# A change to a kernel

A Trainium2 kernel in raw Bass. Each change is traced through the code before it is run; then its result is given, and at the end why.

## The inputs

From the reference program:

~~~python
kernel_name = 'mk_flamingo_gated_d1_seqx_r4_4faa87'
~~~

The reference program's inputs, by name, type and shape:

~~~text
x: float32 [8, 512, 256]
ctx_1024: float32 [8, 512, 256]
g_xattn: float32 [1]
g_ffn: float32 [1]
L0_xattn_wq: float32 [256, 256]
L0_xattn_bq: float32 [256]
L0_xattn_wk: float32 [256, 256]
L0_xattn_bk: float32 [256]
L0_xattn_wv: float32 [256, 256]
L0_xattn_bv: float32 [256]
L0_xattn_wo: float32 [256, 256]
L0_xattn_bo: float32 [256]
L0_xattn_pos_bias: float32 [512, 512]
L0_xattn_gamma: float32 [256]
L0_xattn_beta: float32 [256]
L0_xattn_w1: float32 [256, 1024]
L0_xattn_b1: float32 [1024]
L0_xattn_w2: float32 [1024, 256]
L0_xattn_b2: float32 [256]
L0_ffn_W_r: float32 [256, 256]
L0_ffn_W_k: float32 [256, 256]
L0_ffn_W_v: float32 [256, 256]
L0_ffn_mu_r: float32 [256]
L0_ffn_mu_k: float32 [256]
~~~

## The kernel

This version passes the check below. Parts that the changes do not touch are left out, as marked.

~~~python
from contextlib import ExitStack
import concourse.bass as bass
from concourse import mybir
F32 = mybir.dt.float32
F32R = mybir.dt.float32r
ALU = mybir.AluOpType
ACT = mybir.ActivationFunctionType
AX_X = mybir.AxisListType.X
P = 128
BATCH = 8
T = 512
D = 256
H = 1024
BAND = 64
EPS = 1e-5
TT = T // P
DC = D // P
HC = H // P
NQ = HC // 2
PAIR = 1024
HD = 6
WIN = 2 * P
FAR = 64 + TT
FIN_DVE = 3
FIRST_DVE = 2
NU = 8
C_BQ, C_BK, C_BV, C_GAMMA, C_BETA, C_MUR, C_MUK, C_B1 = range(0, 8 * DC, DC)
C_GX = C_B1 + HC
C_GF = C_GX + 1
NVEC = C_GF + 1
def window(j):
    return min(max(j * P - BAND, 0), T - WIN)
def flamingo_gated_block(nc, A_x, A_ctx, A_vec, A_rows, A_far, A_pos, A_wk, A_wq, A_wv, A_wo,
                         A_w1, A_w2, A_fk, A_fr, A_fv, out):
    ctx = ExitStack()
    with ctx:
        def sb(name, cols, dt=F32):
            return ctx.enter_context(nc.sbuf_tensor(name, [P, cols], dt))[:, :]
        def sem(name):
            return ctx.enter_context(nc.semaphore(name))
        ident = sb("ident", P)
        vec = sb("vec", NVEC)
        half_bq = sb("half_bq", DC)
        gates = sb("gates", 3)
        gamma_t = sb("gamma_t", D)
        beta_t = sb("beta_t", D)
        bo_rows = sb("bo_rows", D)
        gamma_rows = sb("gamma_rows", D)
        bias_rows = sb("bias_rows", D)
        minus_half, minus_one, eps_col = sb("minus_half", TT), sb("minus_one", TT), sb("eps_col", TT)
        unit_cols = [PAIR] * (NU - 1) + [DC * D]
        w_hi = [sb(f"w_hi{u}", unit_cols[u], F32R) for u in range(NU)]
        w_lo = [sb(f"w_lo{u}", unit_cols[u], F32R) for u in range(NU)]
        ew_hi = sb("ew_hi", TT * WIN, F32R)
# ... lines 55 to 66 left out
        y = sb("y", DC * T)
        ek_t = y
        gate_q = sb("gate_q", DC * T)
        ek_hi, ek_lo = sb("ek_hi", TT * D, F32R), sb("ek_lo", TT * D, F32R)
        y_hi, y_lo = ek_hi, ek_lo
        ev_hi, ev_lo = sb("ev_hi", TT * D, F32R), sb("ev_lo", TT * D, F32R)
        sq_hi, sq_lo = ev_hi, ev_lo
        res = sb("res", TT * D)
        val = res
        a_t = sb("a_t", DC * T)
        a_rows = [sb(f"a_rows{p}", TT * D) for p in range(2)]
        a_hi, a_lo = sb("a_hi", DC * T, F32R), sb("a_lo", DC * T, F32R)
        hid = [sb(f"hid{r}", PAIR) for r in range(2)]
        hid_hi = [sb(f"hid_hi{r}", PAIR, F32R) for r in range(2)]
        hid_lo = [sb(f"hid_lo{r}", PAIR, F32R) for r in range(2)]
        x_beta = sb("x_beta", TT * D)
        x1 = sb("x1", TT * D)
        xn_t = sb("xn_t", DC * (T + 1))
        x_in = sb("x_in", TT * D)
# ... lines 86 to 90 left out
        stage = [hid[0], hid[1], x1, out_sb]
        UNIT_STAGE = [0, 1, 0, 1, 2, 3, 2, 3]
        KINDS = ("head", "mid", "ff", "fin")
# ... lines 94 to 101 left out
        ps = ctx.enter_context(nc.psum_tensor("ps", [P, 4 * PAIR], F32))
        def bank(pair, b=0, n=512):
            o = pair * PAIR + 512 * b
            return ps[:, o:o + n]
        def pair(k):
            return ps[:, k * PAIR:(k + 1) * PAIR]
# ... lines 108 to 116 left out
        unit_landed = [sem(f"unit_landed{u}") for u in range(NU)]
        pos_landed = [sem(f"pos_landed{u}") for u in range(2)]
        ident_set, const_set, dve_const, act_const = sem("ident_set"), sem("const_set"), sem("dve_const"), sem("act_const")
        w_hi_done, w_lo_done = sem("w_hi_done"), sem("w_lo_done")
# ... lines 121 to 132 left out
        k_done, kmax_done, kshift_done, kbias_done = sem("k_done"), sem("kmax_done"), sem("kshift_done"), sem("kbias_done")
        ek_done, v_done, q_done, val_done, tanh_q_done, gate_q_done = (sem("ek_done"), sem("v_done"), sem("q_done"),
                                                                     sem("val_done"), sem("tanh_q_done"), sem("gate_q_done"))
        ek_turned, ek_hi_done, ek_lo_done = sem("ek_turned"), sem("ek_hi_done"), sem("ek_lo_done")
        ev_done, ev_hi_done, ev_lo_done = sem("ev_done"), sem("ev_hi_done"), sem("ev_lo_done")
        den_done, num_done, recip_done, ratio_done = sem("den_done"), sem("num_done"), sem("recip_done"), sem("ratio_done")
        y_done, y_hi_done, y_lo_done = sem("y_done"), sem("y_hi_done"), sem("y_lo_done")
        wo_half_done, fv_half_done = sem("wo_half_done"), sem("fv_half_done")
        res_half_done, emb_half_done = sem("res_half_done"), sem("emb_half_done")
        wo_done, res_done, mid_turned = sem("wo_done"), sem("res_done"), sem("mid_turned")
        a_done, a_hi_done, a_lo_done = sem("a_done"), sem("a_hi_done"), sem("a_lo_done")
        w1_done, relu_dve_done, relu_act_done = sem("w1_done"), sem("relu_dve_done"), sem("relu_act_done")
        hid_hi_done, hid_lo_done, w2_done, ff_half_done = (sem("hid_hi_done"), sem("hid_lo_done"), sem("w2_done"),
                                                           sem("ff_half_done"))
        x_beta_done, scaled_done, x1_done = sem("x_beta_done"), sem("scaled_done"), sem("x1_done")
        fin_turned, xn_t_done, delta_done = sem("fin_turned"), sem("xn_t_done"), sem("delta_done")
        xk_done, xr_done = sem("xk_done"), sem("xr_done")
        xk_hi_done, xk_lo_done, xr_hi_done, xr_lo_done = (sem("xk_hi_done"), sem("xk_lo_done"), sem("xr_hi_done"),
                                                              sem("xr_lo_done"))
        fk_done, fr_done, fv_done = sem("fk_done"), sem("fr_done"), sem("fv_done")
# ... lines 153 to 155 left out
        def after(eng, s, count):
            if not isinstance(count, int) or count > 0:
                eng.wait_ge(s, count)
        def most(count, top):
            return min(count, top) if isinstance(count, int) else count
        def has(n):
            return not isinstance(n, int) or 0 <= n < BATCH
        def f32(ap):
            return ap.bitcast(F32)
        def tile(ap, a, n=D):
            return ap[:, a * n:(a + 1) * n]
        def low(eng, dst, src, hi, ready, count, done):
            eng.wait_ge(ready, count)
            eng.tensor_tensor(dst, src, f32(hi), ALU.subtract).then_inc(done, 1)
        def hidden_low(eng, n, q):
            low(eng, hid_lo[q % 2], hid[q % 2], hid_hi[q % 2], hid_hi_done, NQ * n + q + 1, hid_lo_done)
        def xk_low(eng, n):
            low(eng, xk_lo, xk, xk_hi, xk_hi_done, DC * (n + 1), xk_lo_done)
        def xr_low(eng, n):
            low(eng, xr_lo, xr_of(n), xr_hi, xr_hi_done, n + 1, xr_lo_done)
        def y_low(eng, n):
            low(eng, y_lo, y, y_hi, y_hi_done, n + 1, y_lo_done)
        def sq_low(eng, n):
            low(eng, sq_lo, xk, sq_hi, sq_hi_done, n + 1, sq_lo_done)
        def make_emb(eng, n, p):
            eng.wait_ge(ctx_landed, 16 * (n + 1))
            eng.wait_ge(norm_done["head"], TT * (n + 1))
            eng.tensor_tensor(emb[p], norm, emb[p], ALU.add).then_inc(emb_done, 1)
        def is_last(n):
            return isinstance(n, int) and n == BATCH - 1
        def delta_buf(n):
            return x_beta if is_last(n) else out_sb
        def delta_of(eng, n, chunks=range(DC)):
            if is_last(n):
                eng.wait_ge(x1_done, TT * BATCH)
            else:
                after(eng, out_stored, 16 * n)
            for c in chunks:
                o = c * (T + 1)
                eng.wait_ge(xn_t_done, DC * n + c + 1)
                eng.tensor_tensor(tile(delta_buf(n), c, T), xn_t[:, o + 1:o + 1 + T], xn_t[:, o:o + T],
                                  ALU.subtract).then_inc(delta_done, 1)
        def key_pair(n):
            return 1 if is_last(n) else 0
        def xr_of(n):
            return gate_q if is_last(n) else xr
        def out_of(n):
            return xr_of(n) if is_last(n) else out_sb
        def x1_of(n):
            return emb[BATCH % 2] if is_last(n) else x1
        def run_steps(eng, step):
            step(0, 0)
            step(1, 1)
            with eng.Fori(1, 3) as i:
                step(2 * i, 0)
                step(2 * i + 1, 1)
            for n in range(BATCH - 2, BATCH):
                step(n, n % 2)
        def ew_window(j):
            return bank(2 + j // 2, j % 2)[:, window(j):window(j) + WIN]
        HP = [0, 2, 0, 1]
        block = ctx.enter_context(nc.Block())
        def rows_of(a, n):
            return a.rearrange("b (a p) d -> p b a d", p=P)[:, bass.ds(n, 1)]
        SQUARES = {0: (A_wk, A_wq), 1: (A_wv, A_wo), 6: (A_fk, A_fr), 7: (A_fv,)}
        def load_unit(eng, u):
            dst = stage[UNIT_STAGE[u]]
            if u in SQUARES:
                for k, a in enumerate(SQUARES[u]):
                    eng.dma_start(dst[:, 512 * k:512 * (k + 1)].rearrange("p (c n) -> p c n", c=DC),
                                  a.rearrange("(c p) n -> p c n", p=P)).then_inc(unit_landed[u], 16)
            elif u < 4:
                eng.dma_start(dst, A_w1[(u - 2) * P:(u - 1) * P, :]).then_inc(unit_landed[u], 16)
            else:
                eng.dma_start(dst.rearrange("p (c n) -> p c n", c=4),
                              A_w2.rearrange("(c p) n -> p c n", p=P)[:, 4 * (u - 4):4 * (u - 3)]
                              ).then_inc(unit_landed[u], 16)
        def unit_count(u):
            return 16 * (len(SQUARES[u]) if u in SQUARES else 1)
        @block.sync
        def _(sp):
            def batch_dma(sb_tile, dram, n):
                return sb_tile.rearrange("p (b a d) -> p b a d", b=1, a=TT), rows_of(dram, n)
            def load_x(n):
                if has(n - 4) and not (isinstance(n, int) and n < 4):
                    sp.wait_ge(sq_lo_done, n - 3)
                after(sp, norm_done["head"], TT * n)
                sp.dma_start(*batch_dma(x_in, A_x, n)).then_inc(x_landed, 16)
            def load_ctx(n, p):
                after(sp, res_done, n - 1)
                after(sp, emb_done, n)
                sp.dma_start(*batch_dma(emb[p], A_ctx, n)).then_inc(ctx_landed, 16)
            def load_again(n):
                after(sp, x1_done, TT * n)
                sp.dma_start(*batch_dma(x_beta, A_x, n)).then_inc(again_landed, 16)
            def store(n):
                sp.wait_ge(out_done, n + 1)
                sp.dma_start(rows_of(out, n), out_sb.rearrange("p (b a d) -> p b a d", b=1, a=TT)).then_inc(out_stored, 16)
# ... lines 254 to 304 left out
            def with_row(dst, src, row, op, done):
                r = row.rearrange("p (o d) -> p o d", o=1).to_broadcast([P, TT, D])
                pool.tensor_tensor(dst.rearrange("p (a d) -> p a d", a=TT), src.rearrange("p (a d) -> p a d", a=TT), r, op
                                   ).then_inc(done, 1)
            def add_row(ap, row, done):
                with_row(ap, ap, row, ALU.add, done)
            def scale_a(n, p):
                pool.wait_ge(norm_done["mid"], TT * (n + 1))
                after(pool, ff_sum_done, DC * (n - 1))
                with_row(a_rows[p], norm, gamma_rows, ALU.mult, a_scaled_done)
            def finish_a(n, p):
                pool.wait_ge(a_scaled_done, n + 1)
                add_row(a_rows[p], bias_rows, a_rows_done)
            def emb_plus_bo(n, p):
                pool.wait_ge(emb_turned, n + 1)
                pool.wait_ge(rows_landed, 16 * 5)
                add_row(emb[p], bo_rows, emb_bo_done)
            def x_plus_beta(n):
                pool.wait_ge(dve_const, 3)
                pool.wait_ge(again_landed, 16 * (n + 1))
                add_row(x_beta, beta_t, x_beta_done)
            def ev_low(n):
                low(pool, ev_lo, val, ev_hi, ev_hi_done, n + 1, ev_lo_done)
# ... lines 328 to 391 left out
        def _(dve):
# ... lines 393 to 405 left out
            def head_stats(n):
                dve.wait_ge(x_landed, 16 * (n + 1))
                row_stats("head", n, x_in)
            def emb_low(n):
                dve.wait_ge(emb_hi_done, n + 1)
                dve.tensor_tensor(emb_lo, pair(0), f32(emb_hi), ALU.subtract).then_inc(emb_lo_done, 1)
            def key_max(n, src=1):
                dve.wait_ge(k_done, n + 1)
                after(dve, kshift_done, n)
                dve.tensor_reduce(kmax, pair(src).rearrange("p (c t) -> p c t", c=DC), AX_X, ALU.max).then_inc(kmax_done, 1)
                dve.wait_ge(kmax_done, n + 1)
                after(dve, kbias_done, n)
                dve.tensor_tensor(kshift, kmax, vec[:, C_BK:C_BK + DC], ALU.add).then_inc(kshift_done, 1)
                dve.wait_ge(kshift_done, n + 1)
                after(dve, ek_done, DC * n)
                dve.tensor_tensor(kbias, vec[:, C_BK:C_BK + DC], kshift, ALU.subtract).then_inc(kbias_done, 1)
            def pos_max(u):
                dve.wait_ge(pos_masked, 2 * u + 2)
                dve.tensor_reduce(pos_nmax[:, 2 * u:2 * u + 2], stage[2 + u].rearrange("p (a j) -> p a j", a=2), AX_X,
                                  ALU.max, negate=True).then_inc(pos_max_done, 1)
            def keep_values(n, src=1):
                dve.wait_ge(v_done, n + 1)
                after(dve, scaled_done, TT * (n - 1))
                after(dve, norm_done["mid"], TT * n)
                dve.tensor_copy(val, pair(src)).then_inc(val_done, 1)
            def sum_keys(n):
                after(dve, ek_rows_done, n)
                for c in range(DC):
                    dve.wait_ge(ek_done, DC * n + c + 1)
                    dve.tensor_reduce(tile(ek_sums, c, TT), tile(ek_t, c, T).rearrange("p (j t) -> p j t", j=TT), AX_X,
                                      ALU.add).then_inc(ek_summed, 1)
                dve.wait_ge(ek_summed, DC * (n + 1))
                after(dve, sums_done, 2 * n)
                dve.tensor_copy(ek_rows.rearrange("p (c k r) -> p c k r", c=DC, k=3)[:, :, :, 0:TT],
                                ek_sums.rearrange("p (c k j) -> p c k j", c=DC, k=1).to_broadcast([P, DC, 3, TT])
                                ).then_inc(ek_rows_done, 1)
            def keys_low(n):
                dve.wait_ge(ek_hi_done, n + 1)
                dve.tensor_tensor(ek_lo, pair(0), f32(ek_hi), ALU.subtract).then_inc(ek_lo_done, 1)
            def weigh_values(n):
                dve.wait_ge(val_done, n + 1)
                dve.tensor_tensor(val, pair(0), val, ALU.mult).then_inc(ev_done, 1)
            def unit_low(u):
                dve.wait_ge(w_hi_done, u + 1)
                n = unit_cols[u]
                dve.tensor_tensor(w_lo[u][:, :n], stage[UNIT_STAGE[u]][:, :n], f32(w_hi[u])[:, :n],
                                  ALU.subtract).then_inc(w_lo_done, 1)
            def sums_low(n, part):
                dve.wait_ge(sums_hi_done, 2 * n + part + 1)
                src = sums if part == 1 else bank(2, 0, D)
                dve.tensor_tensor(sums_r[64:FAR], src[64:FAR], f32(sums_r)[64:FAR], ALU.subtract).then_inc(sums_lo_done, 1)
            def recip(n, c):
                dve.wait_ge(den_done, DC * n + c + 1)
                if c == 0:
                    dve.wait_ge(ek_turned, n + 1)
                dve.reciprocal(tile(y, c, T), bank(1, c)).then_inc(recip_done, 1)
            def make_y(n):
                for c in range(DC):
                    dve.wait_ge(num_done, DC * n + c + 1)
                    dve.wait_ge(recip_done, DC * n + c + 1)
                    dve.tensor_tensor(tile(y, c, T), bank(2, c), tile(y, c, T), ALU.mult).then_inc(ratio_done, 1)
                dve.wait_ge(gate_q_done, n + 1)
                for c in range(DC):
                    dve.wait_ge(ratio_done, DC * n + c + 1)
                    dve.scalar_tensor_tensor(out=tile(y, c, T), in0=tile(y, c, T), scalar=vec[:, C_BV + c:C_BV + c + 1],
                                             in1=tile(gate_q, c, T), op0=ALU.add, op1=ALU.mult).then_inc(y_done, 1)
            def scale_ff(n):
                dve.wait_ge(mv_done["ff"], TT * (n + 1))
                if x1_of(n) is x1:
                    after(dve, out_done, n)
                else:
                    dve.wait_ge(res_done, n)
                for a in range(TT):
                    dve.scalar_tensor_tensor(out=tile(x1_of(n), a), in0=tile(res, a), scalar=mv["ff"][:, 2 * a:2 * a + 1],
                                             in1=gamma_t, op0=ALU.subtract, op1=ALU.mult).then_inc(scaled_done, 1)
            def finish_x1(n):
                dve.wait_ge(rs_done["ff"], n + 1)
                dve.wait_ge(x_beta_done, n + 1)
                for a in range(TT):
                    dve.wait_ge(scaled_done, TT * n + a + 1)
                    dve.scalar_tensor_tensor(out=tile(x1_of(n), a), in0=tile(x1_of(n), a), scalar=rs["ff"][:, a:a + 1],
                                             in1=tile(x_beta, a), op0=ALU.mult, op1=ALU.add).then_inc(x1_done, 1)
            def ff_sum(n, p):
                after(dve, norm_done["mid"], most(TT * (n + 2), TT * BATCH))
                dve.wait_ge(a_rows_done, n + 1)
                for h in range(2):
                    dve.wait_ge(*((ff_half_done, n + 1) if h == 0 else (w2_done, NQ * (n + 1))))
                    dve.tensor_tensor(tile(res, h, 2 * D), bank(3, h), tile(a_rows[p], h, 2 * D), ALU.add
                                      ).then_inc(ff_sum_done, 1)
            def ff_stats(n, between=None):
                dve.wait_ge(ff_sum_done, DC * (n + 1))
                row_stats("ff", n, res, between)
            def fin_stats(n):
                dve.wait_ge(x1_done, TT * (n + 1))
                row_stats("fin", n, x1_of(n))
            def normalise_tiles(kind, src, tiles):
                for a in tiles:
                    dve.tensor_scalar(tile(norm, a), tile(src, a), rs[kind][:, a:a + 1], nmr[kind][:, a:a + 1],
                                      ALU.mult, ALU.add).then_inc(norm_done[kind], 1)
            def normalise_fin(n):
                dve.wait_ge(mid_turned, most(n + 2, BATCH))
                dve.wait_ge(emb_done, most(n + 4, BATCH))
                dve.wait_ge(a_scaled_done, most(n + 2, BATCH))
                dve.wait_ge(nmr_done["fin"], n + 1)
                normalise_tiles("fin", x1_of(n), range(FIN_DVE))
            def mixed(n, dst, mu, done, chunks):
                for c in chunks:
                    dve.wait_ge(delta_done, DC * n + c + 1)
                    dve.scalar_tensor_tensor(out=tile(dst, c, T), in0=tile(delta_buf(n), c, T), scalar=vec[:, mu + c:mu + c + 1],
                                             in1=xn_t[:, c * (T + 1):c * (T + 1) + T], op0=ALU.mult, op1=ALU.add
                                             ).then_inc(done, 1)
            def mix_k(n, chunks=range(DC)):
                dve.wait_ge(norm_done["head"], most(TT * (n + 4), TT * BATCH))
                mixed(n, xk, C_MUK, xk_done, chunks)
            def mix_r(n, chunks=range(DC)):
                mixed(n, xr_of(n), C_MUR, xr_done, chunks)
            def square(n):
                dve.wait_ge(relu_k_done, n + 1)
                dve.tensor_tensor(xk, xk, pair(key_pair(n)), ALU.mult).then_inc(sq_done, 1)
            def gate_ffn(n, parts=1, h=0):
                def part(ap):
                    return tile(ap, h, PAIR // parts)
                dve.wait_ge(*((fv_half_done, 2) if parts == 2 and h == 0 else (fv_done, n + 1)))
                dve.wait_ge(tanh_r_done, n + 1)
                dve.scalar_tensor_tensor(out=part(out_of(n)), in0=part(xr_of(n)), scalar=1.0, in1=part(pair(0)),
                                         op0=ALU.add, op1=ALU.mult).then_inc(gated_done, 1)
            def make_out(n, parts=1, h=0):
                def part(ap):
                    return tile(ap, h, PAIR // parts)
                dve.wait_ge(gated_done, n + h + 1)
                dve.scalar_tensor_tensor(out=part(out_of(n)), in0=part(out_of(n)), scalar=gates[:, 1:2],
                                         in1=part(x1_of(n)), op0=ALU.mult, op1=ALU.add).then_inc(out_done, 1)
            def attention_sum(n, p):
                dve.wait_ge(wo_done, n + 1)
                dve.wait_ge(emb_bo_done, n + 1)
                after(dve, scaled_done, TT * (n - 1))
                dve.wait_ge(ev_lo_done, n + 1)
                dve.tensor_tensor(res, pair(2), emb[p], ALU.add).then_inc(res_done, 1)
                dve.wait_ge(res_done, n + 1)
                row_stats("mid", n, res)
            def first_attention_sum():
                dve.wait_ge(emb_bo_done, 1)
                dve.wait_ge(ev_lo_done, 1)
                for h in range(2):
                    dve.wait_ge(*((wo_half_done, 1) if h == 0 else (wo_done, 1)))
                    dve.tensor_tensor(tile(res, h, 2 * D), bank(2, h), tile(emb[0], h, 2 * D), ALU.add
                                      ).then_inc(*((res_half_done, 1) if h == 0 else (res_done, 1)))
                    dve.wait_ge(*((res_half_done, 1) if h == 0 else (res_done, 1)))
                    for a in range(2 * h, 2 * h + 2):
                        dve.bn_stats(tile(st["mid"], a, HD), tile(res, a)).then_inc(st_done["mid"], 1)
                dve.wait_ge(st_done["mid"], TT)
                dve.memset(held, 0.0)
                for a in range(TT):
                    dve.bn_aggr(tile(mv["mid"], a, 2), tile(st["mid"], a, HD)).then_inc(mv_done["mid"], 1)
            def make_a(n):
                dve.wait_ge(mid_turned, n + 1)
                after(dve, a_hi_done, DC * n)
                after(dve, a_lo_done, n)
                for c in range(DC):
                    dve.tensor_scalar(tile(a_t, c, T), bank(2, c), vec[:, C_GAMMA + c:C_GAMMA + c + 1],
                                      vec[:, C_BETA + c:C_BETA + c + 1], ALU.mult, ALU.add).then_inc(a_done, 1)
            def a_low(n):
                dve.wait_ge(a_hi_done, DC * (n + 1))
                dve.tensor_tensor(a_lo, a_t, f32(a_hi), ALU.subtract).then_inc(a_lo_done, 1)
            def relu_half(n, q):
                j = NQ * n + q
                dve.wait_ge(w1_done, j + 1)
                after(dve, hid_lo_done, j - 1)
                dve.tensor_scalar(hid[q % 2][:, 0:512], bank(HP[q], 0), vec[:, C_B1 + 2 * q:C_B1 + 2 * q + 1], 0.0,
                                  ALU.add, ALU.max).then_inc(relu_dve_done, 1)
            dve.memset(ek_rows, 0.0).then_inc(const_set, 1)
            dve.memset(xn_t[:, 0:1], 0.0).then_inc(const_set, 1)
            dve.memset(xn_t[:, T + 1:T + 2], 0.0).then_inc(const_set, 1)
            head_stats(0)
            dve.wait_ge(nmr_done["head"], 1)
            normalise_tiles("head", x_in, range(TT - FIRST_DVE, TT))
            dve.wait_ge(ctx_landed, 16)
            dve.wait_ge(norm_done["head"], TT)
            for h in range(2):
                v = tile(emb[0], h, 2 * D)
                dve.tensor_tensor(v, tile(norm, h, 2 * D), v, ALU.add
                                  ).then_inc(*((emb_half_done, 1) if h == 0 else (emb_done, 1)))
            unit_low(0)
            pos_max(0)
# ... lines 590 to 615 left out
            dve.wait_ge(far_hi_done, 1)
            dve.tensor_tensor(far_c[32:64], bank(1, 1)[32:64], f32(far_c)[32:64], ALU.subtract).then_inc(far_lo_done, 1)
            weigh_values(0)
            dve.wait_ge(dve_const, 4)
            def step(i, p):
# ... lines 621 to 625 left out
                    mix_k(a, [0])
                sums_low(i, 1)
                if has(a):
                    mix_k(a, [1])
                if has(d):
                    emb_low(d)
                recip(i, 1)
                if has(a):
                    mix_r(a)
                make_y(i)
                if first:
                    unit_low(2)
                    y_low(dve, i)
                if has(a):
                    square(a)
                if has(d) and not first:
                    key_max(d)
                if isinstance(i, int) and i == 1:
                    unit_low(6)
# ... lines 645 to 659 left out
                if has(b):
                    relu_half(b, 3)
                if has(a):
                    gate_ffn(a)
                    make_out(a)
                if has(e) and not first:
                    head_stats(e)
                if has(b):
                    ff_sum(b, 1 - p)
                make_a(i)
                if first:
                    head_stats(e)
                if has(b):
                    ff_stats(b, lambda: a_low(i))
                else:
                    a_low(i)
                if first:
                    unit_low(4)
                    unit_low(5)
                if has(b):
                    scale_ff(b)
                relu_half(i, 0)
# ... lines 682 to 726 left out
        def _(act):
            def normalise_tile(kind, src, a):
                act.activation(tile(norm, a), tile(src, a), ACT.Identity, bias=nmr[kind][:, a:a + 1],
                               scale=rs[kind][:, a:a + 1]).then_inc(norm_done[kind], 1)
            def normalise(kind, n, src):
                if kind == "head":
# ... lines 733 to 738 left out
                else:
                    act.wait_ge(mid_turned, most(n + 2, BATCH))
                    act.wait_ge(a_scaled_done, most(n + 2, BATCH))
                    act.wait_ge(emb_done, most(n + 4, BATCH))
                act.wait_ge(nmr_done[kind], n + 1)
                short = kind == "mid" and isinstance(n, int) and n == 0
                for a in range(FIN_DVE if kind == "fin" else 0, TT - FIRST_DVE if short else TT):
                    normalise_tile(kind, src, a)
            def unit_high(u):
                act.wait_ge(unit_landed[u], unit_count(u))
                n = unit_cols[u]
                act.activation(w_hi[u][:, :n], stage[UNIT_STAGE[u]][:, :n], ACT.Copy).then_inc(w_hi_done, 1)
            def emb_high(n):
                act.wait_ge(emb_turned, n + 1)
                act.activation(emb_hi, pair(0), ACT.Copy).then_inc(emb_hi_done, 1)
            def exp_keys(n, src=1):
                act.wait_ge(kbias_done, n + 1)
                after(act, y_lo_done, n)
                for c in range(DC):
                    act.activation(tile(ek_t, c, T), bank(src, c), ACT.Exp, bias=kbias[:, c:c + 1]).then_inc(ek_done, 1)
            def tanh_q(n, src=1):
                act.wait_ge(q_done, n + 1)
                after(act, y_done, DC * n)
                for c in range(DC):
                    act.activation(tile(gate_q, c, T), bank(src, c), ACT.Tanh, bias=half_bq[:, c:c + 1], scale=0.5
                                   ).then_inc(tanh_q_done, 1)
            def sigmoid_q(n):
                act.wait_ge(tanh_q_done, DC * (n + 1))
                act.activation(gate_q, gate_q, ACT.Copy, bias=0.5, scale=0.5).then_inc(gate_q_done, 1)
            def ek_high(n):
                act.wait_ge(ek_turned, n + 1)
                after(act, wo_done, n)
                act.activation(ek_hi, pair(0), ACT.Copy).then_inc(ek_hi_done, 1)
            def key_sums_high(n):
                act.wait_ge(sums_done, 2 * n + 1)
                after(act, num_done, DC * n)
                act.activation(sums_r[0:FAR], bank(2, 0, D)[0:FAR], ACT.Copy).then_inc(sums_hi_done, 1)
            def keep_sums(n):
                act.wait_ge(sums_done, 2 * n + 2)
                after(act, sums_lo_done, 2 * n)
                act.activation(sums[0:FAR], bank(2, 1, D)[0:FAR], ACT.Copy).then_inc(sums_kept, 1)
                act.wait_ge(den_done, DC * (n + 1))
                act.wait_ge(sums_kept, n + 1)
                act.activation(sums_r[0:FAR], sums[0:FAR], ACT.Copy).then_inc(sums_hi_done, 1)
            def ev_high(n):
                act.wait_ge(ev_done, n + 1)
                after(act, fv_done, n - 2)
                act.activation(ev_hi, val, ACT.Copy).then_inc(ev_hi_done, 1)
            def turned_copy(n):
                after(act, xr_done, DC * n)
                for c in range(DC):
                    o = c * (T + 1) + 1
                    act.wait_ge(fin_turned, DC * n + c + 1)
                    act.activation(xn_t[:, o:o + T], bank(2, c), ACT.Copy).then_inc(xn_t_done, 1)
            def mixed_high(n):
                for c in range(DC):
                    act.wait_ge(xk_done, DC * n + c + 1)
                    act.activation(tile(xk_hi, c, T), tile(xk, c, T), ACT.Copy).then_inc(xk_hi_done, 1)
            def mixed_r_high(n):
                act.wait_ge(xr_done, DC * (n + 1))
                act.activation(xr_hi, xr_of(n), ACT.Copy).then_inc(xr_hi_done, 1)
            def relu_k(n):
                act.wait_ge(fk_done, n + 1)
                act.wait_ge(xk_lo_done, n + 1)
                act.activation(xk, pair(key_pair(n)), ACT.Relu).then_inc(relu_k_done, 1)
            def tanh_r(n):
                act.wait_ge(fr_done, n + 1)
                act.activation(xr_of(n), pair(2), ACT.Tanh, scale=0.5).then_inc(tanh_r_done, 1)
            def square_high(n):
                act.wait_ge(sq_done, n + 1)
                act.wait_ge(num_done, most(DC * (n + 3), DC * BATCH))
                act.activation(sq_hi, xk, ACT.Copy).then_inc(sq_hi_done, 1)
            def y_high(n):
                act.wait_ge(y_done, DC * (n + 1))
                act.activation(y_hi, y, ACT.Copy).then_inc(y_hi_done, 1)
            def a_high(n):
                after(act, w1_done, NQ * n)
                for c in range(DC):
                    act.wait_ge(a_done, DC * n + c + 1)
                    act.activation(tile(a_hi, c, T), tile(a_t, c, T), ACT.Copy).then_inc(a_hi_done, 1)
            def relu_half(n, q):
                j = NQ * n + q
                act.wait_ge(w1_done, j + 1)
                after(act, hid_lo_done, j - 1)
                act.activation(hid[q % 2][:, 512:PAIR], bank(HP[q], 1), ACT.Relu,
                               bias=vec[:, C_B1 + 2 * q + 1:C_B1 + 2 * q + 2]).then_inc(relu_act_done, 1)
            def hidden_high(n, q):
                j = NQ * n + q
                after(act, w2_done, j - 1)
                act.wait_ge(relu_dve_done, j + 1)
                act.wait_ge(relu_act_done, j + 1)
                act.activation(hid_hi[q % 2], hid[q % 2], ACT.Copy).then_inc(hid_hi_done, 1)
            act.wait_ge(ident_set, 2)
            act.activation(c_col, ident[:, 0:TT], ACT.Tanh).then_inc(c_col_done, 1)
            act.wait_ge(x_landed, 16)
# ... lines 834 to 842 left out
            act.wait_ge(vec_landed, 16)
            act.activation(half_bq, vec[:, C_BQ:C_BQ + DC], ACT.Copy, scale=0.5).then_inc(act_const, 1)
            act.activation(gates[:, 0:1], vec[:, C_GX:C_GX + 1], ACT.Tanh).then_inc(act_const, 1)
            act.activation(gates[:, 2:3], vec[:, C_GF:C_GF + 1], ACT.Tanh).then_inc(act_const, 1)
            unit_high(1)
            act.wait_ge(far_landed, 16)
# ... lines 849 to 951 left out
        def _(pe):
            def mm(o, s, m, start, stop):
                return pe.matmul(o, s, m, start=start, stop=stop, skip_group_check=True)
            def turn(dst, src, done, by_chunk=False):
                for c in range(DC):
                    for a in range(TT):
                        last = pe.transpose(bank(dst, c)[:, a * P:(a + 1) * P],
                                            src[:, D * a + c * P:D * a + (c + 1) * P], ident)
                    if by_chunk or c == DC - 1:
                        last.then_inc(done, 1)
            def turn_back(dst, src, done):
                for a in range(TT):
                    for c in range(DC):
                        last = pe.transpose(tile(pair(dst), a)[:, c * P:(c + 1) * P],
                                            src[:, T * c + a * P:T * c + (a + 1) * P], ident)
                last.then_inc(done, 1)
            def unit(u, k):
                return w_hi[u][:, 512 * k:512 * (k + 1)], w_lo[u][:, 512 * k:512 * (k + 1)]
# ... lines 970 to 986 left out
                def high_part(tiles):
                    for a in tiles:
                        o = tile(pair(dst), a)
                        for k in range(DC):
                            s = act_hi[:, T * k + a * P:T * k + (a + 1) * P]
                            mm(o, s, tile(hi, k), a % 2 == 0 and k == 0, False)
                            mm(o, s, tile(lo, k), False, False)
                def low_part(tiles):
                    for a in tiles:
                        o = tile(pair(dst), a)
                        for k in range(DC):
                            s = act_lo[:, T * k + a * P:T * k + (a + 1) * P]
                            last = mm(o, s, tile(hi, k), False, a % 2 == 1 and k == DC - 1)
                    return last
# ... lines 1001 to 1012 left out
            def relus_read(count):
                after(pe, relu_dve_done, count)
                after(pe, relu_act_done, count)
            def turn_emb(n, p):
                pe.wait_ge(emb_done, n + 1)
                after(pe, ev_done, n)
                turn(0, emb[p], emb_turned)
            def keys(n, dst=1):
                pe.wait_ge(emb_hi_done, n + 1)
                if dst == 1:
                    after(pe, recip_done, DC * n)
                channels_out(dst, unit(0, 0), emb_hi, emb_lo, emb_lo_done, n + 1, k_done)
            def queries(n, dst=1, keys_in=1):
                if keys_in != 1:
                    pe.wait_ge(recip_done, DC * n)
                elif dst == 1:
                    pe.wait_ge(ek_done, DC * (n + 1))
                    relus_read(NQ * (n - 1))
                channels_out(dst, unit(0, 1), emb_hi, emb_lo, emb_lo_done, n + 1, q_done)
            def values(n, dst=1):
                if dst == 1:
                    pe.wait_ge(tanh_q_done, DC * (n + 1))
                rows_out(dst, unit(1, 0), emb_hi, emb_lo, emb_lo_done, n + 1, v_done)
            def turn_keys(n):
                pe.wait_ge(emb_lo_done, n + 1)
                relus_read(NQ * (n - 1) + 1)
                turn_back(0, ek_t, ek_turned)
            def near(dst, c, part, ew, first=False):
                for j in range(TT):
                    o = bank(dst, c)[:, window(j):window(j) + WIN]
                    for w in ew:
                        mm(o, part[:, D * j + c * P:D * j + (c + 1) * P], tile(w, j, WIN),
                           first and j == 0 and w is ew[0], False)
            def weigh(n, part, dst, hi, lo, lo_ready, done):
                opening = isinstance(n, int) and n == 0 and part == 0
                if opening:
                    pe.wait_ge(ew_hi_done, TT)
                    near(dst, 0, hi, (ew_hi,), True)
                    pe.wait_ge(ew_lo_done, TT)
                    near(dst, 0, hi, (ew_lo,))
                else:
                    near(dst, 0, hi, (ew_hi, ew_lo), True)
                if part == 0:
                    pe.wait_ge(lo_ready, n + 1)
                    near(dst, 0, lo, (ew_hi,))
                    after(pe, xn_t_done, DC * (n - 1))
                    relus_read(NQ * (n - 1) + 2)
                    pe.wait_ge(ek_rows_done, n + 1)
                    for c in range(DC):
                        last = pe.transpose(bank(2, 0)[0:FAR, c * P:(c + 1) * P], ek_rows[:, 96 * c:96 * c + FAR], ident)
                else:
                    o = bank(2, 1, D)[0:FAR]
                    for p in (hi, lo):
                        if p is lo:
                            pe.wait_ge(lo_ready, n + 1)
                        for j in range(TT):
                            last = mm(o, tile(tile_rows, j, FAR), tile(p, j), p is hi and j == 0, p is lo and j == TT - 1)
                last.then_inc(sums_done, 1)
                if part == 1:
                    near(dst, 0, lo, (ew_hi,))
                    pe.wait_ge(sums_kept, n + 1)
                if opening:
                    pe.wait_ge(tile_rows_done, 1)
                    pe.wait_ge(far_lo_done, 1)
                near(dst, 1, hi, (ew_hi, ew_lo), True)
                near(dst, 1, lo, (ew_hi,))
                pe.wait_ge(sums_hi_done, 2 * n + part + 1)
                pe.wait_ge(sums_lo_done, 2 * n + part + 1)
                for c in range(DC):
                    mm(bank(dst, c), sums_r[0:FAR, c * P:(c + 1) * P], far_c[0:FAR], False, True).then_inc(done, 1)
            def hidden(n, q, hi_count=None):
                for k in range(DC):
                    if hi_count is not None:
                        pe.wait_ge(a_hi_done, hi_count + k + 1)
                    for b in range(2):
                        m = 2 * q + b
                        for w in (w_hi, w_lo):
                            mm(bank(HP[q], b), w[2 + k][:, m * P:(m + 1) * P], tile(a_hi, k, T), k == 0 and w is w_hi, False)
                pe.wait_ge(a_lo_done, n + 1)
                for b in range(2):
                    m = 2 * q + b
                    for k in range(DC):
                        last = mm(bank(HP[q], b), w_hi[2 + k][:, m * P:(m + 1) * P], tile(a_lo, k, T), False, k == DC - 1)
                last.then_inc(w1_done, 1)
            def add_hidden(n, q):
                r = q % 2
                def add(part, act_part, a, last_part):
                    for b in range(2):
                        m = 2 * q + b
                        s = act_part[:, T * b + a * P:T * b + (a + 1) * P]
                        for w in part:
                            o = mm(tile(pair(3), a), s, tile(w[4 + m // 4], m % 4),
                                   q == 0 and a % 2 == 0 and b == 0 and part is hi_lo and w is w_hi,
                                   last_part and q == NQ - 1 and a % 2 == 1 and b == 1)
                    return o
                hi_lo, hi_only = (w_hi, w_lo), (w_hi,)
                if q == 0:
                    after(pe, ff_sum_done, DC * n)
                pe.wait_ge(hid_hi_done, NQ * n + q + 1)
                for a in range(TT):
                    add(hi_lo, hid_hi[r], a, False)
                pe.wait_ge(hid_lo_done, NQ * n + q + 1)
                for a in range(TT):
                    last = add(hi_only, hid_lo[r], a, True)
                    if q == NQ - 1 and a == TT // 2 - 1:
                        last.then_inc(ff_half_done, 1)
                last.then_inc(w2_done, 1)
            def turn_fin(n):
                pe.wait_ge(norm_done["fin"], TT * (n + 1))
                relus_read(most(NQ * (n + 1) + 2, NQ * BATCH))
                turn(2, norm, fin_turned, by_chunk=True)
            def ffn_k(n):
                pe.wait_ge(emb_lo_done, most(n + 4, BATCH))
                channels_out(key_pair(n), unit(6, 0), xk_hi, xk_lo, xk_lo_done, n + 1, fk_done, xk_hi_done, DC * n)
            def ffn_r(n):
                pe.wait_ge(ratio_done, most(DC * (n + 3), DC * BATCH))
                pe.wait_ge(xn_t_done, DC * (n + 1))
                pe.wait_ge(xr_hi_done, n + 1)
                rows_out(2, unit(6, 1), xr_hi, xr_lo, xr_lo_done, n + 1, fr_done)
            def ffn_v(n, between=None):
                pe.wait_ge(sq_hi_done, n + 1)
                relus_read(most(NQ * (n + 1) + 3, NQ * BATCH))
                rows_out(0, unit(7, 0), sq_hi, sq_lo, sq_lo_done, n + 1, fv_done,
                         fv_half_done if isinstance(n, int) and n >= BATCH - 2 else None, between)
# ... lines 1137 to 1146 left out
            queries(0, 2)
            pe.wait_ge(w_lo_done, 2)
            values(0, 3)
            pe.wait_ge(ek_done, DC)
            turn_keys(0)
            pe.wait_ge(pos_exp_done, TT)
            for u in range(2):
                pe.wait_ge(*((tanh_q_done, DC) if u == 0 else (val_done, 1)))
                for b in range(2):
                    for a in range(TT):
                        j = 2 * u + b
                        last = pe.transpose(bank(2 + u, b)[:, a * P:(a + 1) * P],
                                            stage[2 + a // 2][:, T * (a % 2) + j * P:T * (a % 2) + (j + 1) * P], ident)
                last.then_inc(pos_turned, 1)
            pe.wait_ge(far_masked, TT)
            for a in range(TT):
                last = pe.transpose(bank(1, 1)[0:FAR, a * P:(a + 1) * P], tile(far_in, TT + a, FAR), ident)
            last.then_inc(far_turned, 1)
            def step(i, p):
                a, b, d = i - 2, i - 1, i + 1
                first = isinstance(i, int) and i == 0
                pe.wait_ge(ek_hi_done, i + 1)
                pe.wait_ge(val_done, i + 1)
                weigh(i, 0, 1, ek_hi, ek_lo, ek_lo_done, den_done)
                if has(d):
                    turn_emb(d, 1 - p)
                pe.wait_ge(ev_hi_done, i + 1)
                pe.wait_ge(sums_lo_done, 2 * i + 1)
                weigh(i, 1, 2, ev_hi, ev_lo, ev_lo_done, num_done)
                if has(b):
                    add_hidden(b, 1)
                if has(a):
                    if isinstance(a, int) and a == 0:
                        pe.wait_ge(w_lo_done, NU)
                    ffn_k(a)
                if first:
                    keys(d, 3)
                    queries(d, keys_in=3)
                elif has(d):
                    keys(d)
                if has(a):
                    ffn_r(a)
                if has(b):
                    if has(a):
                        pe.wait_ge(sq_done, a + 1)
                    pe.wait_ge(emb_lo_done, most(b + 3, BATCH))
# ... lines 1193 to 1199 left out
                    pe.wait_ge(recip_done, most(DC * (b + 2), DC * BATCH))
                    hidden(b, 3)
                if has(a):
                    ffn_v(a)
                if has(b):
                    add_hidden(b, 2)
                    add_hidden(b, 3)
                if first:
                    values(d)
                pe.wait_ge(norm_done["mid"], TT * (i + 1))
                turn(2, norm, mid_turned)
                if has(d) and not first:
                    queries(d)
                if has(a):
                    pe.wait_ge(gated_done, a + 1)
                relus_read(NQ * i - 1)
                if first:
                    pe.wait_ge(w_lo_done, 4)
                    pe.wait_ge(emb_lo_done, 2)
                hidden(i, 0, DC * i)
# ... lines 1220 to 1224 left out
                if first:
                    pe.wait_ge(w_lo_done, 5)
                    pe.wait_ge(ek_done, DC * 2)
                add_hidden(i, 0)
# ... lines 1229 to 1252 left out
_SHAPE = (BATCH, T, D)
def kernel(x, ctx_1024, g_xattn, g_ffn, L0_xattn_wq, L0_xattn_bq, L0_xattn_wk, L0_xattn_bk, L0_xattn_wv, L0_xattn_bv,
# ... lines 1255 to 1259 left out
    def columns(v):
        return np.asarray(v).reshape(-1, P).T
    vec = np.concatenate([columns(v) for v in (L0_xattn_bq, L0_xattn_bk, L0_xattn_bv, L0_xattn_gamma, L0_xattn_beta,
                                               L0_ffn_mu_r, L0_ffn_mu_k, L0_xattn_b1)]
                         + [np.broadcast_to(np.asarray(g).reshape(1, 1), (P, 1)) for g in (g_xattn, g_ffn)], axis=1)
# ... lines 1265 to 1279 left out
    for name, a in named.items():
        a = np.ascontiguousarray(a)
        arrays[f"in_{name}"] = a
        args.append(nc.dram_tensor(f"in_{name}", a.shape, mybir.dt.from_np(a.dtype), kind="ExternalInput").ap())
    args.append(nc.dram_tensor("out_0", _SHAPE, F32, kind="ExternalOutput").ap())
# ... lines 1285 to 1288 left out
~~~

## The check

Each version is built for the chip and then run in the instruction-level simulator with its race detector on. The run must end, and the outputs must be finite and agree with the reference within bounds. A version can fail by a data race, a semaphore race, a deadlock, NaN or inf, wrong values, a read of memory that it has not written, or a refusal by the build. The simulator fills memory that was never written with NaN and refuses most reads of bytes that still belong to an earlier tile.

## Change 1, to the kernel above

~~~diff
--- before.py
+++ after.py
@@ -42,6 +42,7 @@
         vec = sb("vec", NVEC)
         half_bq = sb("half_bq", DC)
         gates = sb("gates", 3)
+        b1 = sb("b1", HC)
         gamma_t = sb("gamma_t", D)
         beta_t = sb("beta_t", D)
         bo_rows = sb("bo_rows", D)
@@ -73,7 +74,6 @@
         sq_hi, sq_lo = ev_hi, ev_lo
         res = sb("res", TT * D)
         val = res
-        a_t = sb("a_t", DC * T)
         a_rows = [sb(f"a_rows{p}", TT * D) for p in range(2)]
         a_hi, a_lo = sb("a_hi", DC * T, F32R), sb("a_lo", DC * T, F32R)
         hid = [sb(f"hid{r}", PAIR) for r in range(2)]
@@ -140,7 +140,8 @@
         wo_half_done, fv_half_done = sem("wo_half_done"), sem("fv_half_done")
         res_half_done, emb_half_done = sem("res_half_done"), sem("emb_half_done")
         wo_done, res_done, mid_turned = sem("wo_done"), sem("res_done"), sem("mid_turned")
-        a_done, a_hi_done, a_lo_done = sem("a_done"), sem("a_hi_done"), sem("a_lo_done")
+        a_hi_done, a_lo_done = sem("a_hi_done"), sem("a_lo_done")
+        beta_w1_done, b1_done = sem("beta_w1_done"), sem("b1_done")
         w1_done, relu_dve_done, relu_act_done = sem("w1_done"), sem("relu_dve_done"), sem("relu_act_done")
         hid_hi_done, hid_lo_done, w2_done, ff_half_done = (sem("hid_hi_done"), sem("hid_lo_done"), sem("w2_done"),
                                                            sem("ff_half_done"))
@@ -217,6 +218,7 @@
         block = ctx.enter_context(nc.Block())
         def rows_of(a, n):
             return a.rearrange("b (a p) d -> p b a d", p=P)[:, bass.ds(n, 1)]
+        W1_UNITS = (2, 3)
         SQUARES = {0: (A_wk, A_wq), 1: (A_wv, A_wo), 6: (A_fk, A_fr), 7: (A_fv,)}
         def load_unit(eng, u):
             dst = stage[UNIT_STAGE[u]]
@@ -448,8 +450,13 @@
             def unit_low(u):
                 dve.wait_ge(w_hi_done, u + 1)
                 n = unit_cols[u]
-                dve.tensor_tensor(w_lo[u][:, :n], stage[UNIT_STAGE[u]][:, :n], f32(w_hi[u])[:, :n],
-                                  ALU.subtract).then_inc(w_lo_done, 1)
+                raw, hi, lo = stage[UNIT_STAGE[u]][:, :n], f32(w_hi[u])[:, :n], w_lo[u][:, :n]
+                if u in W1_UNITS:
+                    k = u - W1_UNITS[0]
+                    dve.scalar_tensor_tensor(out=lo, in0=raw, scalar=vec[:, C_GAMMA + k:C_GAMMA + k + 1], in1=hi,
+                                             op0=ALU.mult, op1=ALU.subtract).then_inc(w_lo_done, 1)
+                else:
+                    dve.tensor_tensor(lo, raw, hi, ALU.subtract).then_inc(w_lo_done, 1)
             def sums_low(n, part):
                 dve.wait_ge(sums_hi_done, 2 * n + part + 1)
                 src = sums if part == 1 else bank(2, 0, D)
@@ -557,21 +564,19 @@
                 dve.memset(held, 0.0)
                 for a in range(TT):
                     dve.bn_aggr(tile(mv["mid"], a, 2), tile(st["mid"], a, HD)).then_inc(mv_done["mid"], 1)
-            def make_a(n):
-                dve.wait_ge(mid_turned, n + 1)
-                after(dve, a_hi_done, DC * n)
-                after(dve, a_lo_done, n)
-                for c in range(DC):
-                    dve.tensor_scalar(tile(a_t, c, T), bank(2, c), vec[:, C_GAMMA + c:C_GAMMA + c + 1],
-                                      vec[:, C_BETA + c:C_BETA + c + 1], ALU.mult, ALU.add).then_inc(a_done, 1)
             def a_low(n):
                 dve.wait_ge(a_hi_done, DC * (n + 1))
-                dve.tensor_tensor(a_lo, a_t, f32(a_hi), ALU.subtract).then_inc(a_lo_done, 1)
+                dve.tensor_tensor(a_lo, pair(2), f32(a_hi), ALU.subtract).then_inc(a_lo_done, 1)
+            def make_b1():
+                dve.wait_ge(beta_w1_done, 1)
+                dve.tensor_tensor(b1, bank(3, 0, HC), vec[:, C_B1:C_B1 + HC], ALU.add).then_inc(b1_done, 1)
             def relu_half(n, q):
                 j = NQ * n + q
                 dve.wait_ge(w1_done, j + 1)
                 after(dve, hid_lo_done, j - 1)
-                dve.tensor_scalar(hid[q % 2][:, 0:512], bank(HP[q], 0), vec[:, C_B1 + 2 * q:C_B1 + 2 * q + 1], 0.0,
+                if isinstance(n, int) and j == 0:
+                    dve.wait_ge(b1_done, 1)
+                dve.tensor_scalar(hid[q % 2][:, 0:512], bank(HP[q], 0), b1[:, 2 * q:2 * q + 1], 0.0,
                                   ALU.add, ALU.max).then_inc(relu_dve_done, 1)
             dve.memset(ek_rows, 0.0).then_inc(const_set, 1)
             dve.memset(xn_t[:, 0:1], 0.0).then_inc(const_set, 1)
@@ -666,9 +671,9 @@
                     head_stats(e)
                 if has(b):
                     ff_sum(b, 1 - p)
-                make_a(i)
                 if first:
                     head_stats(e)
+                    make_b1()
                 if has(b):
                     ff_stats(b, lambda: a_low(i))
                 else:
@@ -747,7 +752,12 @@
             def unit_high(u):
                 act.wait_ge(unit_landed[u], unit_count(u))
                 n = unit_cols[u]
-                act.activation(w_hi[u][:, :n], stage[UNIT_STAGE[u]][:, :n], ACT.Copy).then_inc(w_hi_done, 1)
+                if u in W1_UNITS:
+                    k = u - W1_UNITS[0]
+                    act.activation(w_hi[u][:, :n], stage[UNIT_STAGE[u]][:, :n], ACT.Identity,
+                                   scale=vec[:, C_GAMMA + k:C_GAMMA + k + 1]).then_inc(w_hi_done, 1)
+                else:
+                    act.activation(w_hi[u][:, :n], stage[UNIT_STAGE[u]][:, :n], ACT.Copy).then_inc(w_hi_done, 1)
             def emb_high(n):
                 act.wait_ge(emb_turned, n + 1)
                 act.activation(emb_hi, pair(0), ACT.Copy).then_inc(emb_hi_done, 1)
@@ -813,15 +823,17 @@
                 act.activation(y_hi, y, ACT.Copy).then_inc(y_hi_done, 1)
             def a_high(n):
                 after(act, w1_done, NQ * n)
+                act.wait_ge(mid_turned, n + 1)
                 for c in range(DC):
-                    act.wait_ge(a_done, DC * n + c + 1)
-                    act.activation(tile(a_hi, c, T), tile(a_t, c, T), ACT.Copy).then_inc(a_hi_done, 1)
+                    act.activation(tile(a_hi, c, T), bank(2, c), ACT.Copy).then_inc(a_hi_done, 1)
             def relu_half(n, q):
                 j = NQ * n + q
                 act.wait_ge(w1_done, j + 1)
                 after(act, hid_lo_done, j - 1)
+                if isinstance(n, int) and j == 0:
+                    act.wait_ge(b1_done, 1)
                 act.activation(hid[q % 2][:, 512:PAIR], bank(HP[q], 1), ACT.Relu,
-                               bias=vec[:, C_B1 + 2 * q + 1:C_B1 + 2 * q + 2]).then_inc(relu_act_done, 1)
+                               bias=b1[:, 2 * q + 1:2 * q + 2]).then_inc(relu_act_done, 1)
             def hidden_high(n, q):
                 j = NQ * n + q
                 after(act, w2_done, j - 1)
@@ -1080,6 +1092,14 @@
                 pe.wait_ge(sums_lo_done, 2 * n + part + 1)
                 for c in range(DC):
                     mm(bank(dst, c), sums_r[0:FAR, c * P:(c + 1) * P], far_c[0:FAR], False, True).then_inc(done, 1)
+            def fold_beta():
+                for k in range(DC):
+                    pe.wait_ge(unit_landed[W1_UNITS[k]], unit_count(W1_UNITS[k]))
+                for m in range(HC):
+                    for k in range(DC):
+                        last = mm(bank(3, 0)[:, m:m + 1], stage[UNIT_STAGE[W1_UNITS[k]]][:, m * P:(m + 1) * P],
+                                  vec[:, C_BETA + k:C_BETA + k + 1], m == 0 and k == 0, m == HC - 1 and k == DC - 1)
+                last.then_inc(beta_w1_done, 1)
             def hidden(n, q, hi_count=None):
                 for k in range(DC):
                     if hi_count is not None:
@@ -1108,6 +1128,8 @@
                 hi_lo, hi_only = (w_hi, w_lo), (w_hi,)
                 if q == 0:
                     after(pe, ff_sum_done, DC * n)
+                    if isinstance(n, int) and n == 0:
+                        pe.wait_ge(b1_done, 1)
                 pe.wait_ge(hid_hi_done, NQ * n + q + 1)
                 for a in range(TT):
                     add(hi_lo, hid_hi[r], a, False)
@@ -1206,6 +1228,8 @@
                     add_hidden(b, 3)
                 if first:
                     values(d)
+                if first:
+                    fold_beta()
                 pe.wait_ge(norm_done["mid"], TT * (i + 1))
                 turn(2, norm, mid_turned)
                 if has(d) and not first:
~~~

### Trace

1. Hunks in order.
- `b1` [128, 8] is added; `a_t` (4 KiB per partition) is removed.
- Semaphore `a_done` is removed; `beta_w1_done` and `b1_done` are added.
- `W1_UNITS = (2, 3)`.
- DVE `unit_low` for units 2 and 3 computes raw*gamma - hi.
- `make_a` is removed, `a_low` reads `pair(2)`, and `make_b1` reads `bank(3, 0, 8)`. DVE `relu_half` takes `b1` and waits on `b1_done` at j == 0.
- DVE step: `make_a(i)` is gone; `make_b1()` is called when first.
- ACT `unit_high` scales by gamma, `a_high` reads `bank(2, c)`, and `relu_half` takes its bias from `b1`.
- PE `fold_beta` reads `stage[0]`, `stage[1]` and `vec`, and writes bank(3,0) columns 0..7.
- `add_hidden` waits on `b1_done` at n = 0, q = 0.
- PE step 0 calls `fold_beta()` after `values(d)`.

2. Algebra. Before, a = gamma*norm + beta entered w1. Now norm enters gamma*w1, with beta·w1 added to the bias. Unit 2 is `A_w1[0:128]`, paired with gamma column 0; unit 3 is rows 128..255, paired with column 1. Partition p of the stage is input channel k*128+p, which matches `columns(v)`. Hi and lo both derive from raw*gamma, so they sum to it closely. The residual path uses `a_rows`, built from `gamma_rows` and `bias_rows`, and is untouched. The values agree.

3. Accumulation flags in `fold_beta`. At m=0,k=0 start is true, so the bank's bits are cleared and column 0 is written. At m=0,k=1 the column 0 bit is set, so it adds. At m=1,k=0 the bit is clear, so it overwrites, and k=1 adds. The last trip, m=7,k=1, stops. The Trainium skill's PSUM page describes this idiom: one clear per bank, and later groups in disjoint columns. Output partitions are output channels within chunk m, which matches `b1[:, 2q]` and `b1[:, 2q+1]`.

4. Operand legality. Stationary is fp32 [128,128] and moving is fp32 [128,1], both in SBUF; the output is fp32 PSUM. `make_b1` has one PSUM input and one SBUF input. `a_low` likewise has `pair(2)` in PSUM and `a_hi` in SBUF. The `scale` of `unit_high` is a [128,1] operand, a form already used by `normalise_tile`. SBUF use falls by nearly 4 KiB. No objection arises.

5. Are the raw w1 bytes still in `hid[0]` and `hid[1]` when PE reads them? `UNIT_STAGE` sends units 0 and 2 to stage 0, and 1 and 3 to stage 1; units 4..7 use stages 2 and 3. `fold_beta` waits on `unit_landed[2]` and `unit_landed[3]` at 16. The next writer of `hid[0]` is `relu_half(0,0)`, which waits for `w1_done` 1, raised by `hidden(0,0)` behind `fold_beta` on PE, and for `b1_done` 1. `hid[1]` needs `w1_done` 2. Both are closed.

6. Is `vec` ready? PE has already waited on `tanh_q_done`, and that activation uses `half_bq`, written after `vec_landed`. ACT waits on `vec_landed` before the printed `unit_high(1)`; the place of `unit_high(2)` is left out. DVE reaches gamma through `w_hi_done` 3.

7. Removed waits. `make_a` carried `mid_turned`, `a_hi_done` DC*n and `a_lo_done` n. `a_high` now has `mid_turned` n+1 and keeps `w1_done` 4n, so the matmuls of n-1 are finished with `a_hi`. For `a_lo`, `a_low` waits `a_hi_done` 2(n+1), which follows `w1_done` 4n and so follows those reads. At n=0 nothing was written before; at n=3 the counts are 12 and 8; at n=7 they are 28 and 16.

8. Pair 2 now lives longer. Next on PE after `turn(2, norm, mid_turned)` come `queries(d)` in pair 1 and `hidden(i, 0, DC*i)` in pair 0. Inside the latter, `pe.wait_ge(a_lo_done, n + 1)` is passed before any later instruction, so `hidden(i,1)`, which writes pair 2, follows both readers. ACT against DVE on the same banks: `a_low` waits for both `a_hi_done` increments. This is ordered.

9. Cycles? `make_b1` waits on PE's `fold_beta`, which needs `tanh_q_done` 4 through `values(1)` and the landed DMAs. `add_hidden(0,0)` waits on `b1_done`, which needs no later PE work. On ACT, `relu_half(0,0)` needs the same. No cycle appears in the printed lines; part of each step is left out.

10. Who owns bank(3,0) when `fold_beta` writes it? In step 0 PE runs `keys(d, 3)`, so the keys of batch 1 lie in pair 3. Their readers are `key_max(1, 3)` on DVE, through `pair(src)`, and `exp_keys(1, 3)` on ACT, through `bank(src, c)`. The last read is signalled by `ek_done` 4. PE's wait for that is `pe.wait_ge(ek_done, DC * 2)`, just before `add_hidden(i, 0)`, previously the next writer of pair 3. `fold_beta` stands well ahead of it, before `turn(2, norm, mid_turned)`.

11. Does an earlier PE wait cover it? `queries(d, keys_in=3)` takes the first branch, which waits only for `recip_done` 2; it skips `ek_done`. `values(1)` waits for `tanh_q_done` 4, which orders ACT up to `tanh_q(1)`. That covers the keys only if `exp_keys(1, 3)` stands before `tanh_q(1)` on ACT; the ACT step is left out. `tanh_q(1)` itself needs `q_done` 2 and `y_done` 2, not the keys' exponentials. On DVE `key_max(d)` is skipped at its usual place when first, so batch 1's maximum comes at some unprinted place. `fold_beta`'s own waits are `unit_landed` only. `b1_done` in `add_hidden` guards the result, not the previous contents.

12. Consequence if uncovered: the start matmul writes column 0 while ACT or DVE may be reading the same bank and quadrants. That is a write against a pending read, and a bank conflict as well. Columns 0..7 of the keys could change too, but the unordered pair is met first. `norm_done["mid"]` comes after `fold_beta` and cannot help.

13. Weighing. Algebra, flags, `hid`, the longer life of pair 2 and the `b1` handshake all close. The one open place is bank(3,0): the printed guard for its last readers, `ek_done` 4, is placed after the new writer, and the only earlier cover would be an ACT order that is not printed. The forecast is a data race between `fold_beta`'s matmuls and the reads of batch 1's keys, with a pass remaining quite possible if ACT runs the exponentials before `tanh_q(1)`.

Verdict before the run: it fails with a data race (chance of passing: 46 in 100).

### Result

The version failed with a data race.

~~~text
PsumBankConflict: PSUM bank conflict (core 0): DVE READ(ps) and the earlier PE WRITE(ps) both use PSUM bank 6, partitions 0-31, and nothing orders them: the earlier instruction is PE instruction #232 and engine DVE is only synchronized with PE instructions through #202.
Prior Instruction I-2823 :  PE Matmult out=[dt.float32@ps_set+3074:[[4096, 128], [1, 1]]] in=[dt.float32@vec_set+9:[[24, 128], [1, 1]], dt.float32@hid1_set+256:[[1024, 128], [1, 128]]] start_tensor_calc=False stop_tensor_calc=False tile_size=(128, 128) tile_position=(0, 0) 
Current Instruction I-814 : DVE TensorReduce wait:S[kshift_done]>=1 out=[dt.float32@kmax_set:[[2, 128], [1, 2]]] in=[dt.float32@ps_set+3072:[[4096, 128], [512, 2], [1, 512]]] op=AluOpType.max axis=AxisListType.X  update:S[kmax_done]++1
~~~

## Trying a fix

Steps 10 to 12 found this. Bank 6 is `bank(3, 0)`: PE #232 is `fold_beta`'s write at column 2, and the DVE TensorReduce is `key_max(1, 3)`. A repair needs a bank already read out; `bank(0, 0)` is, because `keys` and `values` waited for both emb readers.

~~~diff
--- before.py
+++ after.py
@@ -570,5 +570,5 @@
             def make_b1():
                 dve.wait_ge(beta_w1_done, 1)
-                dve.tensor_tensor(b1, bank(3, 0, HC), vec[:, C_B1:C_B1 + HC], ALU.add).then_inc(b1_done, 1)
+                dve.tensor_tensor(b1, bank(0, 0, HC), vec[:, C_B1:C_B1 + HC], ALU.add).then_inc(b1_done, 1)
             def relu_half(n, q):
                 j = NQ * n + q
@@ -1098,5 +1098,5 @@
                 for m in range(HC):
                     for k in range(DC):
-                        last = mm(bank(3, 0)[:, m:m + 1], stage[UNIT_STAGE[W1_UNITS[k]]][:, m * P:(m + 1) * P],
+                        last = mm(bank(0, 0)[:, m:m + 1], stage[UNIT_STAGE[W1_UNITS[k]]][:, m * P:(m + 1) * P],
                                   vec[:, C_BETA + k:C_BETA + k + 1], m == 0 and k == 0, m == HC - 1 and k == DC - 1)
                 last.then_inc(beta_w1_done, 1)
@@ -1129,6 +1129,4 @@
                 if q == 0:
                     after(pe, ff_sum_done, DC * n)
-                    if isinstance(n, int) and n == 0:
-                        pe.wait_ge(b1_done, 1)
                 pe.wait_ge(hid_hi_done, NQ * n + q + 1)
                 for a in range(TT):
@@ -1241,4 +1239,5 @@
                     pe.wait_ge(w_lo_done, 4)
                     pe.wait_ge(emb_lo_done, 2)
+                    pe.wait_ge(b1_done, 1)
                 hidden(i, 0, DC * i)
                 hidden(i, 1)
~~~

`fold_beta` now writes after `emb_hi_done` 2 and `emb_lo_done` 2, and pair 3 keeps its old guard. `hidden(0, 0)` overwrites pair 0 only after `b1_done` 1. `make_b1` precedes `a_low(0)` on DVE, which `hidden(0, 0)` already needs, so the wait should add no cycle. The remaining risks are an unprinted use of pair 0 in step 0 and a second ordering fault in the longer life of pair 2; both look smaller than the chance of a pass. Chance of passing: 83 in 100.

The patched version passed the check.

The run confirms that `bank(0, 0)` was free there and that the `b1_done` wait closes no cycle; the patched version was not run on a chip. The patch cures the fault and keeps the whole change. It gives up an overlap: in step 0, `hidden(0, 0)` now starts only after `head_stats(e)` and `make_b1()` on DVE. That `keys` and `values` wait for `emb_lo_done` rests partly on the unprinted bodies of `channels_out` and `rows_out`.

## Why change 1 failed

The rule that decides the case is that accesses by two engines to one PSUM bank and quadrant need an ordering between them, whichever columns they touch. The Trainium skill's PSUM page gives it. Before the change, `pe.wait_ge(ek_done, DC * 2)` stood ahead of the next printed writer of pair 3 and protected the keys. On a chip, the unordered write can replace live key values, and simultaneous accesses raise `PSUM_COLLISION`.

The trace in hindsight. Steps 10 and 11 decided it. Step 11 left one way out, the unprinted ACT order with `exp_keys(1, 3)` before `tanh_q(1)`. The result settles this: such an order would have made the `tanh_q_done` 4 wait in `values(1)` cover `key_max` as well, so that the read came before the write, but the message gives the PE write as the earlier of the two.

Step 8 says "Next on PE after `turn(2, norm, mid_turned)` come `queries(d)` in pair 1". In step 0 that call is skipped by `if has(d) and not first`; the conclusion about pair 2 stands. Steps 6, 9 and 11 rested partly on left-out lines. The pass of the patched version, which still calls `fold_beta()` at the same place, agrees with the conclusions of steps 5 to 8: the borrowed bank was the open point.

To carry over. When a new matmul borrows a PSUM bank, list that bank's previous contents and find the PE wait that, directly or through another engine's order, comes after every read of them. A wait that guards the old next writer does not help a new writer placed before it.
